# A change to a kernel

A Trainium2 kernel in raw Bass for eight cores. Each change is traced through the code before it is run; then its result is given, and at the end why.

## The inputs

From the reference program:

~~~python
kernel_name = 'mk_seq_preln_d1_jaxref_1024_f5beac'
def setup_inputs(seed: int = 0):
    np.random.seed(seed)
    _w = jnp.asarray
    def _L0_attn_setup():
        import jax, jax.numpy as jnp
        import numpy as np
        HEADS = 16
        key = jax.random.key(seed)
        k0, k1, k2, k3 = jax.random.split(key, 4)
        B, S, E, D = (4, 2048, 1024, 64)
        return {'x': jax.random.normal(k0, (B, S, E), dtype=jnp.float32), 'Wq': jax.random.normal(k1, (E, D), dtype=jnp.float32) * E ** (-0.5), 'Wk': jax.random.normal(k2, (E, D), dtype=jnp.float32) * E ** (-0.5), 'Wv': jax.random.normal(k3, (E, D), dtype=jnp.float32) * E ** (-0.5)}
    _L0_attn_in = _L0_attn_setup()
    def _L0_ffn_setup():
        import jax, jax.numpy as jnp
        import numpy as np
        DIM = 1024
        def _reference_tuple_inner(x, W_r, W_k, W_v, mu_r, mu_k):
            B, T, C = x.shape
            x_prev = jnp.concatenate([jnp.zeros((B, 1, C), x.dtype), x[:, :-1, :]], axis=1)
            xr = mu_r * x + (1.0 - mu_r) * x_prev
            xk = mu_k * x + (1.0 - mu_k) * x_prev
            r = jax.nn.sigmoid(jnp.einsum('btc,dc->btd', xr, W_r))
            k = jnp.einsum('btc,dc->btd', xk, W_k)
            k_act = jnp.square(jax.nn.relu(k))
            out = r * jnp.einsum('btc,dc->btd', k_act, W_v)
            new_state = x[:, -1, :]
            return (out, new_state)
        key = jax.random.key(seed)
        ks = jax.random.split(key, 6)
        B, T, C = (8, 2048, DIM)
        x = jax.random.normal(ks[0], (B, T, C), dtype=jnp.float32)
        s = 1.0 / np.sqrt(C)
        W_r = jax.random.uniform(ks[1], (C, C), jnp.float32, -s, s)
        W_k = jax.random.uniform(ks[2], (C, C), jnp.float32, -s, s)
        W_v = jax.random.uniform(ks[3], (C, C), jnp.float32, -s, s)
        mu_r = jax.random.uniform(ks[4], (C,), jnp.float32)
        mu_k = jax.random.uniform(ks[5], (C,), jnp.float32)
        return {'x': x, 'W_r': W_r, 'W_k': W_k, 'W_v': W_v, 'mu_r': mu_r, 'mu_k': mu_k}
    _L0_ffn_in = _L0_ffn_setup()
    _d = {
        "L0_attn_x": _L0_attn_in["x"],
        "L0_attn_Wq": _L0_attn_in["Wq"],
        "L0_attn_Wk": _L0_attn_in["Wk"],
        "L0_attn_Wv": _L0_attn_in["Wv"],
        "L0_ffn_W_r": _L0_ffn_in["W_r"],
        "L0_ffn_W_k": _L0_ffn_in["W_k"],
        "L0_ffn_W_v": _L0_ffn_in["W_v"],
        "L0_ffn_mu_r": _L0_ffn_in["mu_r"],
        "L0_ffn_mu_k": _L0_ffn_in["mu_k"],
    }
    _x0 = _d["L0_attn_x"]
    _d["L0_attn_x"] = jax.random.normal(jax.random.fold_in(jax.random.key(seed), 1), (4, 4096, 1024), dtype=_x0.dtype)
    del _x0
    return _d
~~~

## The kernel

This version passes the check below. Parts that the changes do not touch are left out, as marked.

~~~python
import numpy as np
from contextlib import ExitStack
import concourse.bass as bass
import concourse.mybir as mybir
from concourse.bass_utils import run_bass_kernel_spmd
F32 = mybir.dt.float32
BF16 = mybir.dt.bfloat16
AF = mybir.ActivationFunctionType
ALU = mybir.AluOpType
AX = mybir.AxisListType
S = 4096
C = 1024
D = 64
CT = 8
KT = 32
TT = 32
TOWN = 16
# ... lines 18 to 26 left out
FBLK = [1, 2, 3, 0]
LN2SEQ = [3] + list(range(4, 16)) + [0, 1, 2]
# ... lines 29 to 36 left out
def unit_counts(groups):
    units = [u for g in groups for u in g]
    ends = [sum(len(g) for g in groups[:n + 1]) for n in range(len(groups))]
    after = {}
    begun = 0
    ready = ends[0]
    credit = T_EXP[1024]
    for i in range(4, TT):
        for h in range(4):
            credit += T_PIECE
            if t_after(i, h) is not None:
                credit += T_TR
            if h == 2 and i % 4 == 1 and i > 5:
                credit += T_MX
            if h == 1 and i % 4 == 1 and i > 5:
                ready = ends[(i - 5) // 4]
            n = 0
            while begun < ready and credit >= 0:
                credit += T_FILL[units[begun][2]] - T_EXP[units[begun][2]]
                begun += 1
# ... lines 57 to 63 stand in the diff
        for n in range(4):
            groups[n].append((kt, 512 * n, 512))
    for kt in range(4, 8):
        groups[1].append((kt, 0, 1024))
    for kt in range(8, 12):
        groups[2].append((kt, 0, 1024))
    for kt in range(4, 12):
        groups[3].append((kt, 1024, 1024))
    for kt in range(12, 16):
        for i0 in (0, 1024):
            groups[3].append((kt, i0, 1024))
    for kt in range(16, 20):
        for i0 in (0, 1024):
            groups[4].append((kt, i0, 1024))
    for kt in range(16):
        groups[5].append((kt, 2048, 1024))
# ... lines 80 to 88 left out
def build_program():
    nc = bass.Bass("TRN2", target_bir_lowering=False)
    x_in = nc.dram_tensor("x_in", [2048, C], F32, kind="ExternalInput").ap()
    xt_in = nc.dram_tensor("xt_in", [TT, 128, C], F32, kind="ExternalInput").ap()
    wqkv_in = nc.dram_tensor("wqkv_in", [128, CT * 192], F32, kind="ExternalInput").ap()
# ... lines 94 to 111 left out
    for n, g in enumerate(groups):
        for u in g:
# ... lines 114 to 116 left out
            k_ = pieces.get(u[0], 0)
            ell_col.append(8 * u[0] + k_)
            pieces[u[0]] = k_ + 1
# ... lines 120 to 133 left out
    bank = 0
    for u in range(NU):
        if u >= NF2:
            f_of.append((u - NF2 + 2) % 3)
            f_off.append(0)
            continue
# ... lines 140 to 162 left out
    with ctx:
# ... lines 164 to 183 left out
        rstd2 = e(nc.sbuf_tensor("rstd2", [128, TOWN], F32))
        nmr2 = e(nc.sbuf_tensor("nmr2", [128, TOWN], F32))
# ... lines 186 to 198 left out
        wc_cm = [nc.sbuf_tensor("wqkvc", [128, CT, 194], BF16)]
        wqkvc, = opens(wc_cm)
        closes(wc_cm)
        vs = e(nc.sbuf_tensor("vs", [128, KT * D], BF16))
        xf_cm = [nc.sbuf_tensor("xf", [128, TOWN, D], F32)]
# ... lines 204 to 207 left out
        w_cm = [nc.sbuf_tensor("wqkvf", [128, CT, 192], F32),
                nc.sbuf_tensor("wqkvb", [128, CT, 192], BF16),
                nc.sbuf_tensor("x0f", [128, 4, C], F32)]
        wqkvf, wqkvb, x0f = opens(w_cm)
        closes(w_cm)
        x1_cm = [nc.sbuf_tensor("x1", [128, TOWN, C], F32)]
        x1, = [e(cm) for cm in x1_cm]
        r1a_cm = [nc.sbuf_tensor("xT", [128, TT, CT, 128], BF16)]
        xT, = opens(r1a_cm)
        closes(r1a_cm)
        r1b_cm = [nc.sbuf_tensor("wr", [128, 8, C], BF16),
                  nc.sbuf_tensor("wk", [128, 8, C], BF16),
                  nc.sbuf_tensor("wv2", [128, 8, C], BF16),
                  nc.sbuf_tensor("z1T", [128, 8, 1040], BF16)]
        wr, wk, wv2, z1T = [e(cm) for cm in r1b_cm]
        fold_cm = [nc.sbuf_tensor("fold", [128, 896], F32),
                   nc.sbuf_tensor("qq", [128, 4, 2, 128], BF16),
                   nc.sbuf_tensor("vt", [128, KT, D], BF16)]
        fold, qq, vt = opens(fold_cm)
        closes(fold_cm)
        r1c_cm = [nc.sbuf_tensor("xr", [128, 8, 512], BF16),
                  nc.sbuf_tensor("z1", [128, 2, C], BF16),
# ... lines 230 to 235 stand in the diff
        qk, Prot, junk = opens(r2a_cm)
        closes(r2a_cm)
        qk1, qk2 = qk[:, 0, :], qk[:, 1, :]
        r2b_cm = [nc.sbuf_tensor("dxk", [128, 2, 8, 512], BF16),
                  nc.sbuf_tensor("rr", [128, 4, C], BF16),
                  nc.sbuf_tensor("ka", [128, 8, 512], BF16),
                  nc.sbuf_tensor("tmp", [128, C], F32),
                  nc.sbuf_tensor("out_tok", [128, TOWN, D], F32),
                  nc.sbuf_tensor("rl", [128, 2, 1024], BF16)]
        dxk, rr, ka, tmp, out_tok, rl = [e(cm) for cm in r2b_cm]
        w8 = tmp[:, 0:512].rearrange("p (a d) -> p a d", d=D)
        od8 = tmp[:, 512:1024].rearrange("p (a d) -> p a d", d=D)
        F = [e(nc.psum_tensor(f"F{i}", [128, 1024], F32)) for i in range(2)]
        tx_cm = [nc.psum_tensor(f"tx{i}", [128, 8, 128], BF16) for i in range(2)]
        tx = opens(tx_cm)
        closes(tx_cm)
# ... lines 252 to 257 left out
        F.append(e(nc.psum_tensor("F2", [128, 1024], F32)))
        tb_cm = [nc.psum_tensor(f"tb{i}", [128, 8, 128], BF16) for i in range(2)]
        tb = opens(tb_cm)
        closes(tb_cm)
        tf_cm = [nc.psum_tensor(f"tf{i}", [128, 512], F32) for i in range(2)]
        tf = opens(tf_cm)
        closes(tf_cm)
        mxp = pj[3]
        mxt = mt[3][:, :, 0:256]
        acc = e(nc.psum_tensor("acc", [128, TOWN, D], F32))
        sem = lambda name: e(nc.semaphore(name))
        D_ID = sem("D_ID")
        D_W = sem("D_W")
        D_C = sem("D_C")
        D_XT = [sem(f"D_XT{s}") for s in range(len(NX))]
        D_R = [sem(f"D_R{t}") for t in range(TOWN)]
# ... lines 274 to 280 stand in the diff
        P_CS = sem("P_CS")
        V_W = sem("V_W")
        P_PR = sem("P_PR")
        V_ST = sem("V_ST")
        G_ST = sem("G_ST")
        V_E = sem("V_E")
        V_V = sem("V_V")
        P_T = sem("P_T")
        V_T = sem("V_T")
        P_MX = sem("P_MX")
        V_MX = sem("V_MX")
        P_S = sem("P_S")
        A_EXP = sem("A_EXP")
        V_VS = sem("V_VS")
        P_O = sem("P_O")
# ... lines 296 to 301 stand in the diff
        A_SD = sem("A_SD")
        A_Z1 = sem("A_Z1")
        P_T2 = sem("P_T2")
        V_T2 = sem("V_T2")
        A_T2 = sem("A_T2")
        G_C0 = sem("G_C0")
        V_D = sem("V_D")
        V_XR = sem("V_XR")
        V_XK = sem("V_XK")
        P_R = sem("P_R")
        A_SIG = sem("A_SIG")
        P_K = sem("P_K")
        A_RL = sem("A_RL")
        A_KA = sem("A_KA")
        P_F = sem("P_F")
        V_TMP = sem("V_TMP")
        V_Y = sem("V_Y")
        P_H = sem("P_H")
        V_H = sem("V_H")
        G_H = sem("G_H")
        block = e(nc.Block())
        def own_p(kt):
            return P0[:, kt, :] if kt < 16 else Prot[:, kt % 4, :]
        xt_of = [n for n, w in enumerate(NX) for _ in range(w)]
        xt_at = [sum(NX[:n]) for n in range(len(NX))]
# ... lines 327 to 340 stand in the diff
        for q in range(4):
# ... lines 342 to 348 stand in the diff
                         in_=wqkv_in).then_inc(D_W, 16)
            for i in range(2):
                sy.dma_start(out=x0f[:, i, :], in_=xt_in[i]).then_inc(D_XT[i], 16)
            sy.dma_start(out=identf[:, :], in_=id_in).then_inc(D_ID, 16)
            for i in range(2, 4):
                sy.dma_start(out=x0f[:, i, :], in_=xt_in[i]).then_inc(D_XT[i], 16)
            sy.dma_start(out=mu[:, :], in_=mu_in).then_inc(D_C, 16)
            sy.dma_start(out=hmask[:, :], in_=hmask_in).then_inc(D_C, 16)
            sy.dma_start(out=xh[:, :], in_=xh_in).then_inc(D_C, 16)
            for t_ in range(TOWN):
# ... lines 359 to 385 stand in the diff
                        sy.wait_ge(V_Y, 4 * q + j + 1 + h)
                        sy.dma_start(out=y_out[t_ * 128:(t_ + 1) * 128, cs],
                                     in_=x1[:, t_, cs]).then_inc(D_Y, 16)
            sy.wait_ge(D_Y, 16 * (TOWN + 2))
        @block.gpsimd
        def _(g):
            g.wait_ge(D_W, 16)
            for n, w in enumerate(NX):
                if n < 4:
                    continue
                i = xt_at[n]
                g.dma_start(out=xT[:, i:i + w, :, :].rearrange("p n a b -> p n (a b)"),
                            in_=xt_in[i:i + w].rearrange("n p c -> p n c")).then_inc(D_XT[n], 16)
            g.wait_ge(V_C, 1)
            for i in range(TT):
                g.wait_ge(V_ST, 3 * i + 3)
# ... lines 402 to 406 left out
            for t_ in range(TOWN):
                g.wait_ge(D_R[t_], 16)
                n = 4 * t_
                g.tensor_tensor(fold[:, 0:512], x1[:, t_, 0:512], x1[:, t_, 512:1024],
                                ALU.add).then_inc(G_XF, 1)
                g.wait_ge(G_XF, n + 1)
                g.tensor_tensor(fold[:, 512:768], fold[:, 0:256], fold[:, 256:512],
                                ALU.add).then_inc(G_XF, 1)
                g.wait_ge(G_XF, n + 2)
                g.tensor_tensor(fold[:, 768:896], fold[:, 512:640], fold[:, 640:768],
                                ALU.add).then_inc(G_XF, 1)
                g.wait_ge(G_XF, n + 3)
                g.tensor_tensor(xf[:, t_, :], fold[:, 768:832], fold[:, 832:896],
                                ALU.add).then_inc(G_XF, 1)
                if t_ == 4:
                    g.dma_start(out=wk[:, :, :].rearrange("p a b -> p (a b)"),
                                in_=wk_in).then_inc(D_WK, 16)
                if t_ == 8:
                    g.dma_start(out=wv2[:, :, :].rearrange("p a b -> p (a b)"),
                                in_=wv2_in).then_inc(D_WV2, 16)
            for i in (1, 2):
                a, b = LN2GRP[i]
                g.wait_ge(V_ST2, 7 * i + 6)
                g.wait_ge(R_ST2, i)
# ... lines 431 to 437 stand in the diff
            g.tensor_tensor(hs[:, 4:5], hs[:, 3:4], mhalf[:, 0:1], ALU.pow).then_inc(G_H, 1)
        @block.vector
        def _(v):
            v.memset(mhalf[:, :], -0.5).then_inc(V_C, 1)
            v.memset(onesb[:, :], 1.0).then_inc(V_C, 1)
            v.memset(dumb[:, :], 0.0).then_inc(V_C, 1)
            v.memset(onesf[:, :], 1.0).then_inc(V_C, 1)
            v.memset(wqkvc[:, :, 192:194], 1.0).then_inc(V_W, 1)
            v.wait_ge(D_W, 16)
            for h in range(2):
                v.tensor_copy(wqkvb[:, 4 * h:4 * h + 4, :],
                              wqkvf[:, 4 * h:4 * h + 4, :]).then_inc(V_W, 1)
            v.wait_ge(P_CS, 1)
            v.tensor_scalar(wmean[:, :], mxp[:, 0:192], RC, None, ALU.mult).then_inc(V_W, 1)
            v.wait_ge(V_W, 4)
            for h in range(2):
                v.tensor_tensor(wqkvc[:, 4 * h:4 * h + 4, 0:192], wqkvf[:, 4 * h:4 * h + 4, :],
                                bass.AP(wmean, 0, [[192, 128], [0, 4], [1, 192]]),
# ... lines 456 to 458 left out
            v.tensor_scalar(identc[:, :], identf[:, :], RC, None, ALU.mult).then_inc(V_C, 1)
            def stats(i):
# ... lines 461 to 464 left out
                v.tensor_scalar(nmean[:, i:i + 1], b[:, 192:193], -RC, None,
                                ALU.mult).then_inc(V_ST, 1)
                v.scalar_tensor_tensor(gj[:, i % 2, :], b[:, 256:384], EPS * C, identc[:, :],
                                       ALU.add, ALU.mult,
                                       accum_out=ssq[:, i:i + 1]).then_inc(V_ST, 1)
                v.wait_ge(V_ST, 3 * i + 2)
                v.scalar_tensor_tensor(vpe[:, i:i + 1], nmean[:, i:i + 1], nmean[:, i:i + 1],
                                       ssq[:, i:i + 1], ALU.mult, ALU.subtract,
                                       reverse1=True).then_inc(V_ST, 1)
            def qkv_evac(i):
# ... lines 475 to 477 left out
                v.tensor_scalar(qq[:, i % 4, :, :],
                                bass.AP(pj[i % 3], 0, [[512, 128], [0, 2], [1, 128]]),
                                rstd[:, i:i + 1], None, ALU.mult).then_inc(V_E, 1)
                v.tensor_scalar(vt[:, i, :], pj[i % 3][:, 128:192], rstd[:, i:i + 1], None,
                                ALU.mult).then_inc(V_V, 1)
# ... lines 483 to 491 left out
            for i in range(TT):
# ... lines 493 to 501 left out
                elif i % 4 >= 2:
# ... lines 503 to 510 left out
            for kt in range(KT):
# ... lines 512 to 517 left out
                v.tensor_scalar(vs[:, kt * D:(kt + 1) * D], vkt(kt),
                                rell[:, kt:kt + 1], None, ALU.mult).then_inc(V_VS, 1)
            def ln2_x1(s):
                t_ = LN2SEQ[s]
                v.wait_ge(D_R[t_], 16)
                v.wait_ge(G_XF, 4 * t_ + 4)
                v.tensor_tensor(
                    x1[:, t_, :], x1[:, t_, :],
                    bass.AP(out_tok, t_ * D, [[TOWN * D, 128], [0, 16], [1, D]]),
                    ALU.add).then_inc(V_X1, 1)
            def ln2_stats(i):
                a, b = LN2GRP[i]
                n = 7 * i
                o = out_tok[:, a:b, :]
# ... lines 532 to 536 left out
                v.scalar_tensor_tensor(w, xf[:, a:b, :], 0.125, o,
                                       ALU.mult, ALU.add).then_inc(V_ST2, 1)
                v.wait_ge(V_ST2, n + 1)
                v.scalar_tensor_tensor(od, bass.AP(so, a, [[TOWN, 128], [1, b - a], [0, D]]),
                                       -1.0 / D, o, ALU.mult, ALU.add).then_inc(V_ST2, 1)
                v.wait_ge(V_ST2, n + 3)
                v.tensor_tensor(w, w, od, ALU.mult).then_inc(V_ST2, 1)
# ... lines 544 to 546 left out
                v.scalar_tensor_tensor(vpe2[:, a:b], sp[:, a:b], 1.0 / D, vpe[:, a:b],
                                       ALU.mult, ALU.add).then_inc(V_ST2, 1)
                v.scalar_tensor_tensor(nmean2[:, a:b], so[:, a:b], -1.0 / D, nmean[:, a:b],
                                       ALU.mult, ALU.add).then_inc(V_ST2, 1)
            def ln2_shift(i):
                a, b = LN2GRP[i]
                if i == 0:
                    v.wait_ge(A_SD, 1)
                    v.reciprocal(rstd2[:, a:b], vpe2[:, a:b]).then_inc(R_ST2, 1)
                v.wait_ge(V_ST2, 7 * i + 7)
                v.wait_ge(R_ST2, i + 1)
                v.tensor_tensor(nmr2[:, a:b], nmean2[:, a:b], rstd2[:, a:b],
                                ALU.mult).then_inc(V_NM, 1)
            def mix_d(c0, w, o, q, n_d):
                v.tensor_tensor(dxk[:, q % 2, :, o:o + w], z1T[:, :, c0:c0 + w],
                                z1T[:, :, c0 - 1:c0 + w - 1], ALU.subtract).then_inc(V_D, 1)
                v.wait_ge(V_D, n_d)
            def mix_r(c0, w, o, q):
                for ct in range(CT):
# ... lines 566 to 572 stand in the diff
                v.wait_ge(V_XR, xr_n(q, 3))
                for ct in range(CT):
                    ins = v.scalar_tensor_tensor(
                        dxk[:, q % 2, ct, :], dxk[:, q % 2, ct, :], mu[:, 8 + ct:9 + ct],
                        z1T[:, ct, c0 - 1:c0 + 511], ALU.mult, ALU.add)
                    if ct == CT - 1 or q == 0:
# ... lines 579 to 586 stand in the diff
            def result(q, j):
                t_ = 4 * FBLK[q] + j
                v.wait_ge(P_F, 4 * q + j + 1)
                v.wait_ge(A_SIG, 4 * q + j + 1)
                if q or j:
                    v.wait_ge(V_Y, 4 * q + j)
                if 4 * q + j < 15:
                    v.tensor_tensor(tmp[:, :], f_unit("V", q, j)[:, :], rr[:, j, :],
                                    ALU.mult).then_inc(V_TMP, 1)
                    v.wait_ge(V_TMP, 4 * q + j + 1)
                    v.tensor_tensor(x1[:, t_, :], x1[:, t_, :], tmp[:, :],
                                    ALU.add).then_inc(V_Y, 1)
                else:
                    for h, cs in enumerate(LASTCS):
                        v.wait_ge(P_F, 16 + h)
                        v.tensor_tensor(tmp[:, cs], last_f(cs), rr[:, j, cs],
                                        ALU.mult).then_inc(V_TMP, 1)
                        v.wait_ge(V_TMP, 16 + h)
                        v.tensor_tensor(x1[:, t_, cs], x1[:, t_, cs], tmp[:, cs],
                                        ALU.add).then_inc(V_Y, 1)
            v.wait_ge(A_TOK, 1)
            v.wait_ge(G_XF, 4 * TOWN)
# ... lines 609 to 620 stand in the diff
            v.wait_ge(D_C, 48)
            v.wait_ge(A_T2, 1)
# ... lines 623 to 635 stand in the diff
                mix_k(q)
                if q == 1:
                    v.wait_ge(P_H, 3)
                    v.wait_ge(V_H, 3)
                    v.reduce_sum(hs[:, 0:2],
                                 tf[1][:, 0:16].rearrange("p (a b) -> p a b", b=8),
                                 axis=AX.X).then_inc(V_H, 1)
                    v.wait_ge(V_H, 4)
                    v.tensor_scalar(hs[:, 5:7], hs[:, 0:2], RC, None,
                                    ALU.mult).then_inc(V_H, 1)
                    v.wait_ge(V_H, 5)
                    v.tensor_tensor(hs[:, 2:3], hs[:, 5:6], hs[:, 5:6],
                                    ALU.mult).then_inc(V_H, 1)
                    v.wait_ge(V_H, 6)
                    v.scalar_tensor_tensor(hs[:, 3:4], hs[:, 6:7], EPS, hs[:, 2:3],
                                           ALU.add, ALU.subtract).then_inc(V_H, 1)
                if q == 0:
                    v.wait_ge(V_H, 1)
                    v.tensor_scalar(hx[:, 0:8], xh[:, :], hs[:, 7:8], None,
                                    ALU.add).then_inc(V_H, 1)
                    v.wait_ge(V_H, 2)
                    v.tensor_tensor(hx[:, 8:16], hx[:, 0:8], hx[:, 0:8],
                                    ALU.mult).then_inc(V_H, 1)
                    v.wait_ge(A_TOK, 3)
                    ln2_stats(1)
                    ln2_x1(5)
                    ln2_x1(6)
                    ln2_shift(1)
                    ln2_x1(7)
                    ln2_x1(8)
                    ln2_stats(2)
                    ln2_shift(2)
# ... lines 668 to 673 stand in the diff
                    v.wait_ge(G_H, 1)
                    v.tensor_scalar(hz[:, :], hx[:, 0:8], hs[:, 5:6], hs[:, 4:5],
                                    ALU.subtract, ALU.mult).then_inc(V_H, 1)
                    v.wait_ge(V_H, 8)
                    v.tensor_scalar(z1T[:, :, 15], hz[:, :], hmask[:, 0:1], None,
                                    ALU.mult).then_inc(V_H, 1)
                    v.wait_ge(V_H, 9)
                if q < 3:
                    if q == 0:
                        v.wait_ge(G_C0, 1)
                    if q >= 1:
                        v.wait_ge(P_K, 4 * q)
                    mix_half(q + 1, 0)
                    if q == 0:
                        result(q, 0)
                        result(q, 1)
# ... lines 690 to 694 left out
        def _(t):
            ident = identb[:, :]
            def gram(i, a=0, b=CT, first=True):
                for ct in range(a, b):
                    t.matmul(pj[i % 3][:, 256:384], xT[:, i, ct, :], xT[:, i, ct, :],
                             start=(first and ct == 0), stop=(ct == CT - 1),
                             skip_group_check=True)
            def proj(i, a=0, b=CT):
                for ct in range(a, b):
                    if i == 0 and ct % 4 == 0:
                        t.wait_ge(V_W, 5 + ct // 4)
                    ins = t.matmul(pj[i % 3][:, 0:193], xT[:, i, ct, :], wqkvc[:, ct, 0:193],
                                   start=False, stop=(ct == CT - 1), skip_group_check=True)
                if b == CT:
# ... lines 709 to 763 left out
            def out_mm(kt):
                t.wait_ge(V_VS, 3 * kt + 3)
                for i, t_ in enumerate(LN2OUT):
                    ins = t.matmul(acc[:, t_, :], own_p(kt)[:, t_ * 128:(t_ + 1) * 128],
                                   vs[:, kt * D:(kt + 1) * D],
# ... lines 769 to 772 left out
            begun = 0
            def scores(n):
                nonlocal begun
                for _ in range(n):
                    fill(begun)
                    begun += 1
# ... lines 779 to 784 left out
            for ct in range(CT):
                if ct % 4 == 0:
                    t.wait_ge(V_W, 2 + ct // 4)
                ins = t.matmul(mxp[:, 0:192], onesb[:, :], wqkvb[:, ct, :], start=(ct == 0),
                               stop=(ct == CT - 1), skip_group_check=True)
# ... lines 790 to 796 left out
            proj(1)
            t.wait_ge(V_C, 5)
            for i in range(2, 4):
                for h in range(4):
                    PR(i, h)
                    if t_after(i, h) is not None:
                        T(t_after(i, h))
            warm_up(12)
            T(1)
            warm_up(6)
            MX(0)
            for i in range(4, TT):
                for h in range(4):
                    PR(i, h)
                    if t_after(i, h) is not None:
                        T(t_after(i, h))
# ... lines 813 to 818 stand in the diff
            scores(NB - begun)
            t.wait_ge(V_MX, 8)
            for u_ in range(NB, NU):
                fill(u_)
                if u_ in out_after:
                    out_mm(out_after[u_])
            for kt in out_seq[len(out_after):]:
                out_mm(kt)
            t.wait_ge(A_EXP, NU)
            for kt in range(KT):
                for h in range(2):
                    ins = t.matmul(F[0][64 * h:64 * h + 64, 0:1],
                                   vs[:, kt * D:(kt + 1) * D],
                                   junkL[:, halo_unit[kt] % 3, 1054 - kt:1055 - kt],
                                   start=(kt == 0), stop=(kt == KT - 1),
                                   skip_group_check=True,
# ... lines 835 to 844 stand in the diff
            def f_free(*p):
                if f_at[p] >= 3:
                    kind, q, i = FSEQ[f_at[p] - 3]
                    if kind == "R":
                        t.wait_ge(A_SIG, 4 * q + i + 1)
                    elif kind == "K":
                        t.wait_ge(A_RL, 4 * q + i + 1)
                    else:
                        t.wait_ge(V_TMP, 4 * q + i + 1)
            def R(q, j):
# ... lines 855 to 867 stand in the diff
                                       wr[:, ct, hh * 512:(hh + 1) * 512],
                                       start=(ct == 0), stop=(ct == CT - 1),
                                       skip_group_check=True)
                ins.then_inc(P_R, 1)
            def K(q, k_):
                if q == 0 and k_ == 0:
                    t.wait_ge(D_WK, 16)
                else:
                    t.wait_ge(V_XK, xk_n(q) if q else 8)
                f_free("K", q, k_)
                f = f_unit("K", q, k_)
                for dd in range(2):
                    dt = 2 * k_ + dd
                    for ct in range(CT):
                        if q == 0 and k_ == 0 and dd == 0:
                            t.wait_ge(V_XK, ct + 1)
                        ins = t.matmul(f[:, dd * 512:(dd + 1) * 512],
                                       wk[:, ct, dt * 128:(dt + 1) * 128],
                                       dxk[:, q % 2, ct, :],
                                       start=(ct == 0), stop=(ct == CT - 1),
                                       skip_group_check=True)
                ins.then_inc(P_K, 1)
            def V(q, j):
# ... lines 891 to 894 left out
                if 4 * q + j == 15:
                    for cs in LASTCS:
                        for dt in range(CT):
                            ins = t.matmul(last_f(cs), ka[:, dt, j * 128:(j + 1) * 128],
                                           wv2[:, dt, cs],
                                           start=(dt == 0),
                                           stop=(dt == CT - 1), skip_group_check=True)
                        ins.then_inc(P_F, 1)
                    return
                for i in range(16):
                    dt, hh = i // 2, i % 2
                    if j == 0 and i % 4 == 0:
                        t.wait_ge(A_KA, 4 * q + dt // 2 + 1)
                    ins = t.matmul(f[:, hh * 512:(hh + 1) * 512],
                                   ka[:, dt, j * 128:(j + 1) * 128],
                                   wv2[:, dt, hh * 512:(hh + 1) * 512],
                                   start=(dt == 0), stop=(dt == CT - 1),
                                   skip_group_check=True)
                ins.then_inc(P_F, 1)
            def warm(n):
                for i in range(n):
# ... lines 916 to 936 stand in the diff
                             skip_group_check=True).then_inc(P_H, 1)
        @block.scalar
        def _(sc):
            sc.wait_ge(V_C, 3)
            sc.activation(dumb[:, 1:2], dumb[:, 0:1], AF.Exp)
            for i in range(4):
                sc.wait_ge(D_XT[i], 16)
                sc.activation(xT[:, i, :, :].rearrange("p a b -> p (a b)"), x0f[:, i, :],
                              AF.Copy).then_inc(A_CX, 1)
            def exps(u_):
                kt, i0, w = units[u_]
                if u_ in mx_first:
                    sc.wait_ge(V_MX, mx_first[u_])
                if i0 == 0 and kt >= 20:
                    sc.wait_ge(P_O, out_pos[kt - 4] + 1)
                if i0 < 2048:
                    dst = own_p(kt)[:, i0:i0 + w]
                elif i0 == 2048:
# ... lines 955 to 957 left out
                sc.wait_ge(P_S, ps_after[u_])
                sc.activation(dst, F[f_of[u_]][:, f_off[u_]:f_off[u_] + w], AF.Exp, bias=negm[:, kt:kt + 1],
                              accum_out=ellp[:, ell_col[u_]:ell_col[u_] + 1]
                              ).then_inc(A_EXP, 1)
            for u_ in range(NU):
                exps(u_)
            sc.activation(dumb[:, 2:3], dumb[:, 0:1], AF.Sqrt)
            sc.wait_ge(P_O, KT)
            sc.activation(out_tok[:, 3:8, :], acc[:, 3:8, :], AF.Copy).then_inc(A_TOK, 1)
            sc.wait_ge(P_O, KT + 1)
            sc.activation(out_tok[:, 8:16, :], acc[:, 8:16, :], AF.Copy).then_inc(A_TOK, 1)
            sc.activation(out_tok[:, 0:3, :], acc[:, 0:3, :], AF.Copy).then_inc(A_TOK, 1)
            def ln2_apply(s):
                t_ = LN2SEQ[s]
                sc.wait_ge(V_X1, vx1_n(s))
                sc.wait_ge(V_NM, ln2_grp(t_) + 1)
                if s == 3:
                    sc.wait_ge(P_T2, 1)
# ... lines 976 to 986 stand in the diff
                    sc.wait_ge(V_TMP, 4 * (q - 1) + j + 1)
                sc.activation(rr[:, j, :], f_unit("R", q, j)[:, :], AF.Sigmoid).then_inc(A_SIG, 1)
            def relu_sq(q, k_):
                sc.wait_ge(P_K, 4 * q + k_ + 1)
                sc.activation(rl[:, k_ % 2, :], f_unit("K", q, k_)[:, :], AF.Relu).then_inc(A_RL, 1)
                if q >= 1 and k_ == 0:
                    sc.wait_ge(P_F, 4 * q)
                sc.wait_ge(A_RL, 4 * q + k_ + 1)
                sc.activation(ka[:, 2 * k_:2 * k_ + 2, :].rearrange("p a b -> p (a b)"),
                              rl[:, k_ % 2, :], AF.Square).then_inc(A_KA, 1)
# ... lines 997 to 1039 stand in the diff
    x = np.ascontiguousarray(np.asarray(L0_attn_x, dtype=np.float32))
    Wq = np.asarray(L0_attn_Wq, dtype=np.float32)
    Wk = np.asarray(L0_attn_Wk, dtype=np.float32)
    Wv = np.asarray(L0_attn_Wv, dtype=np.float32)
    Wr = np.asarray(L0_ffn_W_r, dtype=np.float32)
    Wkf = np.asarray(L0_ffn_W_k, dtype=np.float32)
    Wvf = np.asarray(L0_ffn_W_v, dtype=np.float32)
    mur = np.asarray(L0_ffn_mu_r, dtype=np.float32)
    muk = np.asarray(L0_ffn_mu_k, dtype=np.float32)
    def rows(w):
        n = w.shape[1]
        return np.ascontiguousarray(w.reshape(8, 128, n).transpose(1, 0, 2).reshape(128, 8 * n))
    wqkv = rows(np.concatenate([Wq, Wk, Wv], axis=1))
    wr, wk, wv2 = rows(Wr.T), rows(Wkf.T), rows(Wvf.T)
    mu_sb = np.ascontiguousarray(
        np.concatenate([mur.reshape(8, 128).T, muk.reshape(8, 128).T], axis=1))
# ... lines 1056 to 1060 left out
    for c in range(8):
# ... lines 1062 to 1065 left out
        xt = np.ascontiguousarray(
            xp.reshape(TT, 128, CT, 128).transpose(0, 3, 2, 1)).reshape(TT, 128, C)
# ... lines 1068 to 1082 left out
~~~

## The check

Each version is built for the chip and then run in the instruction-level simulator with its race detector on. The run must end, and the outputs must be finite and agree with the reference within bounds. A version can fail by a data race, a semaphore race, a deadlock, NaN or inf, wrong values, a read of memory that it has not written, or a refusal by the build. The simulator fills memory that was never written with NaN and refuses most reads of bytes that still belong to an earlier tile.

## Change 1, to the kernel above

~~~diff
--- before.py
+++ after.py
@@ -57,7 +57,7 @@
                 n += 1
             credit = min(credit, T_EXP[1024])
             after[i, h] = n
-    return after, begun
+    return after, begun + 3
 def unit_order():
     groups = [[], [], [], [], [], [], [], []]
     for kt in range(4):
@@ -230,6 +230,7 @@
                   nc.sbuf_tensor("z1k", [128, C], BF16),
                   nc.sbuf_tensor("fill1", [128, 448], F32)]
         xr, z1, z1k, _f1 = [e(cm) for cm in r1c_cm]
+        oz = _f1[:, 0:D]
         r2a_cm = [nc.sbuf_tensor("qk", [128, 2, S], BF16),
                   nc.sbuf_tensor("Prot", [128, 4, 2048], BF16),
                   nc.sbuf_tensor("junk", [128, 3, 1024], BF16)]
@@ -274,7 +275,6 @@
         D_WR = sem("D_WR")
         D_WK = sem("D_WK")
         D_WV2 = sem("D_WV2")
-        D_T2 = [sem(f"D_T2{i}") for i in range(2)]
         D_Y = sem("D_Y")
         A_CX = sem("A_CX")
         V_C = sem("V_C")
@@ -296,6 +296,7 @@
         A_TOK = sem("A_TOK")
         G_XF = sem("G_XF")
         V_X1 = sem("V_X1")
+        V_ZK = sem("V_ZK")
         V_ST2 = sem("V_ST2")
         R_ST2 = sem("R_ST2")
         V_NM = sem("V_NM")
@@ -327,14 +328,14 @@
         def vkt(kt):
             return vt[:, kt, :]
         c_blk = lambda q: 16 + 512 * (FBLK[q] % 2)
-        xr_n = lambda q, j: 8 + j if q == 0 else 2 * q + 10 + j // 2
+        xr_n = lambda q, j: 8 * j + 8 if q == 0 else 2 * q + 31 + j // 2
         xk_n = lambda q: 8 + q
         LN2GRP = [(3, 8), (8, 16), (0, 3)]
         ln2_grp = lambda t_: 0 if 3 <= t_ < 8 else 1 if t_ >= 8 else 2
         x1_n = lambda q, j: 2 + 4 * q + j
-        NP2 = 3
-        X1SEQ = [1, 0, 2, 3, 4]
-        vx1_n = lambda s: (X1SEQ.index(s) if s < 5 else s) + 1
+        ln2_tile = lambda s: LN2SEQ[s] if s < 16 else 3
+        X1SEQ = [1, 2, 3, 4, 0]
+        vx1_n = lambda s: s if 1 <= s < 13 else s + 1 if s else 13
         LASTCS = [slice(0, 512), slice(512, 768), slice(768, 1024)]
         last_f = lambda cs: tf[0][:, 0:256] if cs.start == 768 else f_unit("V", 3, 3)[:, cs]
         FSEQ = []
@@ -342,7 +343,6 @@
             FSEQ += [(kind, q, i) for kind in "RKV" for i in range(4)]
         f_at = {p: i for i, p in enumerate(FSEQ)}
         f_unit = lambda *p: F[f_at[p] % 3]
-        t2_n = lambda s: 16 * ((s - NP2) // 2 + 1)
         @block.sync
         def _(sy):
             sy.dma_start(out=wqkvf[:, :, :].rearrange("p a b -> p (a b)"),
@@ -359,27 +359,7 @@
                 sy.wait_ge(P_O, out_pos[t_] + 1)
                 sy.dma_start(out=x1[:, t_, :],
                              in_=x_in[t_ * 128:(t_ + 1) * 128, :]).then_inc(D_R[t_], 16)
-            for s in range(NP2, 5):
-                c0 = 16 + 128 * (LN2SEQ[s] % 8)
-                sy.wait_ge(A_Z1, s + 1)
-                sy.dma_start_transpose(out=z1T[:, :, c0:c0 + 128],
-                                       in_=z1[:, s % 2, :]).then_inc(D_T2[s % 2], 16)
             for q in range(4):
-                if q < 3:
-                    for j in range(4):
-                        s = x1_n(q + 1, j) - 1
-                        t_ = LN2SEQ[s] if s < 16 else 3
-                        c0 = 16 + 128 * (t_ % 8)
-                        if s < 16:
-                            sy.wait_ge(A_Z1, s + 1)
-                        else:
-                            sy.wait_ge(D_T2[s % 2], t2_n(s - 2))
-                        if q >= 1:
-                            sy.wait_ge(V_XK, xk_n(q - 1))
-                        sy.dma_start_transpose(
-                            out=z1T[:, :, c0:c0 + 128],
-                            in_=z1[:, s % 2, :] if s < 16 else z1k[:, :]
-                            ).then_inc(D_T2[s % 2], 16)
                 for j in range(4):
                     t_ = 4 * FBLK[q] + j
                     for h, cs in enumerate(LASTCS if 4 * q + j == 15 else [slice(0, C)]):
@@ -431,7 +411,7 @@
                 g.tensor_tensor(rstd2[:, a:b], vpe2[:, a:b],
                                 bass.AP(mhalf, 0, [[2, 128], [0, b - a]]),
                                 ALU.pow).then_inc(R_ST2, 1)
-            g.wait_ge(D_T2[0], t2_n(4))
+            g.wait_ge(A_T2, 4)
             g.wait_ge(V_XK, xk_n(0))
             g.tensor_copy(z1T[:, :, 15:16], z1T[:, :, 1039:1040]).then_inc(G_C0, 1)
             g.wait_ge(V_H, 7)
@@ -566,7 +546,7 @@
                     ins = v.scalar_tensor_tensor(
                         xr[:, ct, o:o + w], dxk[:, q % 2, ct, o:o + w], mu[:, ct:ct + 1],
                         z1T[:, ct, c0 - 1:c0 + w - 1], ALU.mult, ALU.add)
-                    if ct == CT - 1 or q == 0 and o == 0:
+                    if ct == CT - 1 or q == 0:
                         ins.then_inc(V_XR, 1)
             def mix_k(q):
                 c0 = c_blk(q)
@@ -579,8 +559,7 @@
                         ins.then_inc(V_XK, 1)
             def mix_half(q, h):
                 c0 = c_blk(q) + 256 * h
-                for s in (x1_n(q, 2 * h) - 1, x1_n(q, 2 * h + 1) - 1):
-                    v.wait_ge(D_T2[s % 2], t2_n(s))
+                v.wait_ge(A_T2, x1_n(q, 2 * h + 1) - 1)
                 mix_d(c0, 256, 256 * h, q, 3 + 2 * q + h)
                 v.wait_ge(P_R, 4 * (q - 1) + 2 * h + 2)
                 mix_r(c0, 256, 256 * h, q)
@@ -609,12 +588,18 @@
             ln2_stats(0)
             ln2_x1(X1SEQ[0])
             ln2_shift(0)
+            v.wait_ge(V_NM, 1)
+            v.tensor_scalar(oz[:, :], out_tok[:, 3, :], rstd2[:, 3:4], nmr2[:, 3:4],
+                            ALU.mult, ALU.add).then_inc(V_ZK, 1)
+            v.wait_ge(V_ZK, 1)
+            v.wait_ge(D_R[3], 16)
+            v.scalar_tensor_tensor(z1k[:, :].rearrange("p (a b) -> p a b", b=D),
+                                   x1[:, 3, :].rearrange("p (a b) -> p a b", b=D),
+                                   rstd2[:, 3:4], bass.AP(_f1, 0, [[448, 128], [0, 16], [1, D]]),
+                                   ALU.mult, ALU.add).then_inc(V_ZK, 1)
             ln2_x1(X1SEQ[1])
             v.wait_ge(P_H, 2)
             v.tensor_copy(hs[:, 7:8], F[0][:, 0:1]).then_inc(V_H, 1)
-            ln2_x1(X1SEQ[2])
-            ln2_x1(X1SEQ[3])
-            ln2_x1(X1SEQ[4])
             v.wait_ge(P_T2, 2)
             v.tensor_copy(z1T[:, :, c_blk(0) - 1:c_blk(0)],
                           tx[0][:, :, 127:128]).then_inc(V_T2, 1)
@@ -623,13 +608,15 @@
             v.wait_ge(V_T2, 1)
             mix_d(c_blk(0), 128, 0, 0, 1)
             mix_r(c_blk(0), 128, 0, 0)
+            ln2_x1(X1SEQ[2])
+            ln2_x1(X1SEQ[3])
             v.wait_ge(A_T2, 2)
             mix_d(c_blk(0) + 128, 128, 128, 0, 2)
             mix_r(c_blk(0) + 128, 128, 128, 0)
-            v.wait_ge(D_T2[1], t2_n(3))
+            v.wait_ge(A_T2, 3)
             mix_d(c_blk(0) + 256, 128, 256, 0, 3)
             mix_r(c_blk(0) + 256, 128, 256, 0)
-            v.wait_ge(D_T2[0], t2_n(4))
+            v.wait_ge(A_T2, 4)
             mix_d(c_blk(0) + 384, 128, 384, 0, 4)
             mix_r(c_blk(0) + 384, 128, 384, 0)
             for q in range(4):
@@ -668,6 +655,8 @@
                 if q == 1:
                     for s in range(9, 13):
                         ln2_x1(s)
+                    v.wait_ge(V_ZK, 2)
+                    ln2_x1(0)
                 if q == 2:
                     for s in range(13, 16):
                         ln2_x1(s)
@@ -813,6 +802,7 @@
                     if h == 2 and i % 4 == 1 and i > 5:
                         MX((i - 5) // 4)
                     scores(n_after[i, h])
+            scores(2)
             T(15)
             scores(1)
             MX(7)
@@ -835,10 +825,17 @@
                                    tile_position=(0, 64 * h))
                     if kt == KT - 1:
                         ins.then_inc(P_H, 1)
-            def T2(s, n, to):
-                t.wait_ge(A_Z1, n)
+            def T2(s, to):
+                if s == 0:
+                    t.wait_ge(V_ZK, 2)
+                elif s < 16:
+                    t.wait_ge(A_Z1, s)
+                if s >= 4:
+                    t.wait_ge(A_T2, s - 2)
+                if s == 9:
+                    t.wait_ge(V_H, 4)
                 for ct in range(CT):
-                    src = (z1k[:, ct * 128:(ct + 1) * 128] if s == 0
+                    src = (z1k[:, ct * 128:(ct + 1) * 128] if s in (0, 16)
                            else z1[:, s % 2, ct * 128:(ct + 1) * 128])
                     ins = t.transpose(to[:, ct, :], src, ident)
                 ins.then_inc(P_T2, 1)
@@ -855,13 +852,13 @@
                 if q == 0 and j == 0:
                     t.wait_ge(D_WR, 16)
                     t.wait_ge(V_H, 1)
-                else:
+                elif q:
                     t.wait_ge(V_XR, xr_n(q, j))
                 f_free("R", q, j)
                 f = f_unit("R", q, j)
                 for ct in range(CT):
-                    if q == 0 and j == 0:
-                        t.wait_ge(V_XR, ct + 1)
+                    if q == 0:
+                        t.wait_ge(V_XR, 8 * j + ct + 1)
                     for hh in range(2):
                         ins = t.matmul(f[:, hh * 512:(hh + 1) * 512],
                                        xr[:, ct, j * 128:(j + 1) * 128],
@@ -916,21 +913,36 @@
                     t.matmul(F[1][:, 0:512], ident, qk2[:, 0:512], start=True, stop=True,
                              skip_group_check=True)
             warm(11)
-            T2(1, 1, tx[1])
+            T2(1, tx[1])
             warm(1)
-            T2(0, 2, tx[0])
+            T2(0, tx[0])
             warm(2)
             t.wait_ge(A_TOK, 3)
-            T2(2, 3, tb[0])
+            T2(2, tb[0])
             warm(1)
+            T2(3, tb[1])
             for q in range(4):
+                n = x1_n(q + 1, 0) - 1
                 for j in range(4):
                     R(q, j)
+                    if q == 0 and j == 0:
+                        T2(4, tb[0])
+                if q in (1, 2):
+                    T2(n, tb[n % 2])
+                    T2(n + 1, tb[(n + 1) % 2])
                 for k_ in range(4):
                     K(q, k_)
+                    if q in (1, 2) and k_ in (1, 2):
+                        T2(n + 1 + k_, tb[(n + 1 + k_) % 2])
+                if q == 0:
+                    T2(n, tb[n % 2])
+                    T2(n + 1, tb[(n + 1) % 2])
                 for j in range(4):
                     V(q, j)
+                    if q == 0 and j < 2:
+                        T2(n + 2 + j, tb[(n + 2 + j) % 2])
                 if q == 0:
+                    t.wait_ge(A_T2, 8)
                     t.wait_ge(V_C, 2)
                     t.wait_ge(V_H, 3)
                     t.matmul(tf[1][:, 0:16], onesf[:, :], hx[:, :], start=True, stop=True,
@@ -976,11 +988,18 @@
                 elif s == 4:
                     sc.wait_ge(P_T2, 3)
                 elif s > 4:
-                    sc.wait_ge(D_T2[s % 2], t2_n(s - 2))
-                sc.activation(z1k[:, :] if s == 0 else z1[:, s % 2, :], x1[:, t_, :],
+                    sc.wait_ge(P_T2, s - 1)
+                sc.activation(z1[:, s % 2, :], x1[:, t_, :],
                               AF.Identity,
                               bias=nmr2[:, t_:t_ + 1],
                               scale=rstd2[:, t_:t_ + 1]).then_inc(A_Z1, 1)
+            def z_move(s):
+                c0 = 16 + 128 * (ln2_tile(s) % 8)
+                sc.wait_ge(P_T2, s + 1 if s > 1 else 1)
+                if s >= 9:
+                    sc.wait_ge(V_XK, xk_n((s - 9) // 4))
+                sc.activation(z1T[:, :, c0:c0 + 128], (tx[1] if s == 1 else tb[s % 2])[:, :, :],
+                              AF.Copy).then_inc(A_T2, 1)
             def sig(q, j):
                 sc.wait_ge(P_R, 4 * q + j + 1)
                 if q >= 1:
@@ -997,43 +1016,56 @@
             sc.wait_ge(V_ST2, 6)
             sc.activation(vpe2[:, 3:8], vpe2[:, 3:8], AF.Sqrt).then_inc(A_SD, 1)
             ln2_apply(1)
-            ln2_apply(0)
-            sc.wait_ge(P_T2, 1)
-            sc.activation(z1T[:, :, c_blk(0):c_blk(0) + 128], tx[1][:, :, :],
-                          AF.Copy).then_inc(A_T2, 1)
+            z_move(1)
             ln2_apply(2)
             ln2_apply(3)
-            sc.wait_ge(P_T2, 3)
-            sc.activation(z1T[:, :, c_blk(0) + 128:c_blk(0) + 256], tb[0][:, :, :],
-                          AF.Copy).then_inc(A_T2, 1)
+            z_move(2)
+            z_move(3)
             ln2_apply(4)
             sc.activation(dumb[:, 3:4], dumb[:, 0:1], AF.Sigmoid)
             for q in range(4):
-                for j in range(4):
-                    sig(q, j)
-                nx = [x1_n(q + 1, j) - 1 for j in range(4)] if q < 3 else []
+                n = x1_n(q + 1, 0) - 1
                 if q == 0:
+                    sig(q, 0)
+                    z_move(4)
+                    sig(q, 1)
+                    sig(q, 2)
+                    sig(q, 3)
                     relu_sq(q, 0)
                     relu_sq(q, 1)
-                    ln2_apply(nx[0])
-                    ln2_apply(nx[1])
+                    ln2_apply(n)
+                    ln2_apply(n + 1)
                     relu_sq(q, 2)
                     relu_sq(q, 3)
-                    ln2_apply(nx[2])
-                    ln2_apply(nx[3])
-                    continue
-                if nx:
-                    ln2_apply(nx[0])
-                relu_sq(q, 0)
-                if nx:
-                    ln2_apply(nx[1])
-                relu_sq(q, 1)
-                if nx:
-                    ln2_apply(nx[2])
-                relu_sq(q, 2)
-                if nx and nx[3] < 16:
-                    ln2_apply(nx[3])
-                relu_sq(q, 3)
+                    z_move(n)
+                    ln2_apply(n + 2)
+                    z_move(n + 1)
+                    ln2_apply(n + 3)
+                    z_move(n + 2)
+                    z_move(n + 3)
+                elif q < 3:
+                    sig(q, 0)
+                    sig(q, 1)
+                    ln2_apply(n)
+                    sig(q, 2)
+                    ln2_apply(n + 1)
+                    sig(q, 3)
+                    z_move(n)
+                    z_move(n + 1)
+                    relu_sq(q, 0)
+                    ln2_apply(n + 2)
+                    relu_sq(q, 1)
+                    z_move(n + 2)
+                    if n + 3 < 16:
+                        ln2_apply(n + 3)
+                    relu_sq(q, 2)
+                    z_move(n + 3)
+                    relu_sq(q, 3)
+                else:
+                    for j in range(4):
+                        sig(q, j)
+                    for k_ in range(4):
+                        relu_sq(q, k_)
     return nc
 def kernel(L0_attn_x, L0_attn_Wq, L0_attn_Wk, L0_attn_Wv,
            L0_ffn_W_r, L0_ffn_W_k, L0_ffn_W_v, L0_ffn_mu_r, L0_ffn_mu_k):
~~~

### Trace

1. The hunks, in order.
- `unit_counts` returns `begun + 3`.
- `oz` names 64 columns of the filler `_f1`.
- `D_T2` goes and `V_ZK` comes.
- `xr_n`, `X1SEQ` and `vx1_n` are renumbered, and `t2_n` goes.
- SP loses every DMA transpose.
- GpSimd waits on `A_T2` 4.
- `mix_r(0)` increments on every ct.
- `mix_half` waits on `A_T2`.
- Vector builds `z1k` from raw x, and `ln2_x1` calls move.
- PE gains `scores(2)`, a `T2` for s up to 16, and per-ct waits in `R(0,j)`.
- ScalarE gains `z_move` and is reordered.

2. Unit counts. The loop leaves `begun` = b. PE now issues `scores(2)`, `T(15)`, `scores(1)`, which is b+3, matching the returned value. How that value sets `NF2` or `NB`, and what group 7 holds, are left out. The printed lines show two more units moved ahead of `T(15)` and the count moved by the same amount. No fault shows.

3. Who owns `fill1`? fold, qq and vt take 3584 + 2048 + 4096 = 9728 bytes. On reopening, xr takes 0–8192, z1 up to 12288, z1k up to 14336 and fill1 up to 16128. So z1k and fill1 lie past the closed buffers, if the space is handed out in order. qk, Prot and junk open afterwards with r1c still held. `oz` is written before it is read.

4. Is the value of `z1k` right? LN gives (x+o)·rstd + nmr. The code writes `oz` = o·rstd + nmr, waits `V_ZK` 1, then computes x·rstd + oz over 16 blocks of 64. That needs x1[:,3,:] still raw. `X1SEQ[0]` is now 1, and `ln2_x1(0)` runs only in q = 1, after `v.wait_ge(V_ZK, 2)`. rstd2 and nmr2 are covered by `R_ST2` 1 and `V_NM` 1, out_tok by `A_TOK` 1, x by `D_R[3]`. Both pointer scalars are F32 and all operands are in SBUF: legal.

5. `V_X1`. The order is s = 1, 2, 3, 4, then 5–8 in q=0, 9–12 and 0 in q=1, 13–15 in q=2. Counts are s for 1–12, 13 for s=0, and 14–16 for 13–15, which is `vx1_n`. The tile-3 add must also precede `result(3,3)`: `ln2_apply(13)` waits for 14, and its result reaches Vector through PE and `A_T2`.

6. `V_XR`. Four `mix_r` calls of 8 give 32 for q=0. Then q=1 gives 33, 34 and q=3 gives 37, 38. `xr_n(1,0)` = 33, `xr_n(3,3)` = 38, `xr_n(0,3)` = 32. `R(0,j)` waits 8j+ct+1 before each ct, ending at 32.

7. PE transpose counts. The order is 1, 0, 2, 3, 4, 5, … 16, so `P_T2` is 1 for s=1, 2 for s=0, else s+1, as `z_move` waits. ScalarE applies 1 to 15 in order, so `A_Z1` is s. Reuse of z1[s%2]: s=3 waits for 1, s=4 for 3, later s for s−1, which is exactly T2(s−2). `z_move` runs 1 to 16, so `A_T2` is s.

8. PSUM banks. By the allocation order, tb can share banks with acc and tf, and tx with F2 (some openings are left out). T2(2) and T2(3) follow `A_TOK` 3. T2(s≥4) waits `A_T2` s−2, so its tb bank has been read. The tf[1] matmul waits `A_T2` 8, past z_move(7) on tb[1]; T2(9), the next write there, waits `V_H` 4, the increment of the reduce that reads tf[1]. The Trainium skill says that two engines on one bank and quadrant collide, reads included; these waits separate them.

9. tx against F2. `R(0,2)` is the first R in F2. Its wait on `V_XR` 17 comes after Vector's waits for `V_T2` 1 and `A_T2` 3, so both readers of tx are done. `last_f` on tf[0] comes after `R(3,·)`, which needs `A_T2` 14 and 16 through Vector.

10. Can z_move overwrite z1T columns still wanted? z_move(8) writes tile 11, columns 400–527, and column 527 is the shift column of `mix_k(0)`; it carries no `V_XK` wait. But T2(8) follows `K(0,3)`, which needed `V_XK` 8, and z_move(8) needs `P_T2` 9. z_move(16) also writes column 527, read by `mix_k(2)`, while its own wait is only `V_XK` 9. T2(16) follows `K(2,2)`, which waits for `V_XK` 10, so `P_T2` 17 closes it.

11. Column 1039: GpSimd copies it to column 15, and z_move(12) rewrites it. T2(12) follows `R(1,0)`, waiting for `V_XR` 33, which Vector issues after `G_C0`. Ordered. z_move(9) to (12) wait for `V_XK` 8, and 13 to 15 for 9, when blocks 0 and 1 have been mixed.

12. Do the engines meet in a cycle at the start? ScalarE needs `V_X1` 3 for `ln2_apply(3)`; Vector issues that after the first mix, which needs only `A_T2` 1, already given. T2(3) before `R(0,0)` needs `A_Z1` 3. T2(4) sits after `R(0,0)` and needs `A_Z1` 4 and `A_T2` 2; `sig(0,0)` comes before `z_move(4)`, so `R(0,3)` gets `A_T2` 4.

13. End of q=0. `mix_half(1,0)` needs `A_T2` 6. z_move(5) and (6) need T2(5) and T2(6), right after `K(0,3)`, and `ln2_apply(7)` between them needs `V_X1` 7, issued before the mix. `V(0,3)` needs `V_TMP` 1, issued after that mix. PE then waits `A_T2` 8, whose T2(8) is after `V(0,1)`. No cycle.

14. q=1. `ln2_apply(9)` needs `V_X1` 9, after `mix_k(1)` and the tf[1] reduction; PE did that matmul before `R(1,0)`. T2(11) after `K(1,1)` needs `A_Z1` 11, given before `relu_sq(1,1)`; z_move(11) comes after it. T2(12) after `K(1,2)` needs `A_Z1` 12 and `A_T2` 10, both earlier on ScalarE than `relu_sq(1,2)`.

15. q=2 and the tail. T2(15) needs `A_Z1` 15, T2(16) needs `A_T2` 14 and reads the unchanged z1k. `mix_half(3,1)` waits 16, the total of `A_T2`. With q=3 no T2 or z_move is issued. SP's output loop uses no removed semaphore.

16. The riskiest access is z_move(16) on column 527, closed by T2(16) standing behind `K(2,2)` and its `V_XK` 10. What remains is the score-unit shift, whose allocation is unprinted. The forecast is a pass.

Verdict before the run: it passes the check (chance of passing: 83 in 100).

### Result

The version passed the check.

## Why change 1 passed

A near version failed with a data race:

~~~text
PsumBankConflict: PSUM bank conflict (core 0): PE WRITE(tf1) and the earlier Activation READ(tb1) both use PSUM bank 7, partitions 0-31, and nothing orders them: the earlier instruction is Activation instruction #174 and engine PE is only synchronized with Activation instructions through #173.
Prior Instruction I-4551 : ACT Activation out=[dt.bfloat16@z1T_set+272:[[8320, 128], [1040, 8], [1, 128]]] in=[dt.bfloat16@tb1_set:[[1024, 128], [1, 1024]], 0, 1, 0] func=ActivationFunctionType.Copy  update:S[A_T2]++1
[cut]
~~~

From that version to this one:

~~~diff
--- before.py
+++ after.py
@@ -943,4 +943,5 @@
                         T2(n + 2 + j, tb[(n + 2 + j) % 2])
                 if q == 0:
+                    t.wait_ge(A_T2, 8)
                     t.wait_ge(V_C, 2)
                     t.wait_ge(V_H, 3)
~~~

The easiest place to break is the halo matmul into `tf[1]` after `V(0,3)`. The message puts `tf1` and `tb1` in PSUM bank 7, and change 1 makes `tb[1]` busy there: `T2(5)` and `T2(7)` write it, and ScalarE reads it in `z_move`.

The near version's blamed read has output offset 272 = 16 + 128·2 and updates `A_T2`. Tiles 10 (`LN2SEQ[7]`) and 2 (`LN2SEQ[15]`) give that offset from `tb[1]`, but `z_move(15)` needs `T2(15)`, which PE issues in q=2, after the matmul. So it is `z_move(7)`, the seventh `A_T2` increment.

Without the added line, the printed waits tell PE less. `T2(8)` waits for `A_T2` 6 and for `A_Z1` 8. ScalarE's order is `ln2_apply(n + 3)`, `z_move(n + 2)`, `z_move(n + 3)` with n = 5, so `A_Z1` 8 comes just before `z_move(7)`. That fits "only synchronized with Activation instructions through #173", with #174 the read; that #173 is `ln2_apply(8)` is likely. `V_H` 3 adds nothing about that read.

`t.wait_ge(A_T2, 8)` covers counts 7 and 8, so both tb banks have been read. In the other direction, `T2(9)` waits for `V_H` 4, the increment of the reduce that reads `tf[1]`.

The rule comes from the message, and the Trainium skill's PSUM page agrees: two engines must be ordered by bank and quadrant, even on different tensors.

On a chip. No chip run of this version is shown, and a pass in the simulator leaves that open.

The trace in hindsight. The forecast was right. Step 8 decided it: it closed the `tf[1]` matmul with `A_T2` 8 and `T2(9)` with `V_H` 4. Step 16 ranked `z_move(16)` riskier than this pair.

Step 2 is false in "the count moved by the same amount": `scores(2)` adds two units, while the return goes from `begun` to `begun + 3`, three.

Step 12 is false in "needs only `A_T2` 1": Vector also waits there for `P_H` 2, `P_T2` 2, `D_C` 48 and `V_T2` 1.

Step 2's use of the count, step 8's full bank map and step 13's `V_TMP` 1 (the head of `V` is unprinted) rested on left-out lines. The pass settles the unit-count doubt for this check; the message confirms that `tb1` and `tf1` share a bank.

To carry over. When transposes move from DMA to PE through reused PSUM tiles, check every other tensor in those banks: PE's next write to the same bank and quadrant must be ordered after the last evacuating read itself, and a wait that reaches only an earlier increment on the same engine does not do that.
